# A change to a kernel

A Trainium2 kernel in raw Bass. Each change is traced through the code before it is run; then its result is given, and at the end why.

## The kernel

This version passes the check below. Parts that the changes do not touch are left out, as marked.

~~~python
import numpy as np
from contextlib import ExitStack
import concourse.bass as bass
from concourse import mybir
F32 = mybir.dt.float32
BF16 = mybir.dt.bfloat16
I32 = mybir.dt.int32
ALU = mybir.AluOpType
ACT = mybir.ActivationFunctionType
AX = mybir.AxisListType
NB, S, D = 4, 512, 128
NT = NB * S // 128
H, DH = 16, 8
C0 = 10000.0
MAGIC = 12582912.0
NEG = -3.0e38
CH2 = 26
CH3 = 36
class Queues:
    def __init__(self, nc, ctx):
        self.nc, self.ctx = nc, ctx
        self.names = ("pe", "dve", "act", "pool", "sp")
        self.sem = {n: ctx.enter_context(nc.semaphore("q_" + n)) for n in self.names}
# ... lines 24 to 26 left out
    def _waits(self, en, deps):
# ... lines 28 to 40 left out
        for key, (sem, val) in need.items():
            if self.seen[en].get(key, 0) < val:
                self.seen[en][key] = val
                out.append((sem, val))
        return out
    def _put(self, en, fn, deps, inc):
        waits = self._waits(en, deps)
        def go(e):
            for sem, val in waits:
                e.wait_ge(sem, val)
            ins = fn(e)
            if inc is not None:
                ins.then_inc(*inc)
        self.todo[en].append(go)
    def last(self, en):
        return (en, self.sem[en], self.count[en]) if self.count[en] else None
    def op(self, en, fn, *deps):
        self.count[en] += 1
        self._put(en, fn, deps, (self.sem[en], 1))
# ... lines 60 to 62 left out
    def group(self, name):
        return [name, self.ctx.enter_context(self.nc.semaphore("d_" + name)), 0]
    def dma(self, en, grp, out, in_, *deps, **kw):
        grp[2] += 16
        self._put(en, lambda e: e.dma_start(out, in_, **kw), deps, (grp[1], 16))
        return (grp[0], grp[1], grp[2])
# ... lines 69 to 98 left out
def build(nc, ctx, T, out):
    q = Queues(nc, ctx)
    def sb(name, shape, dt=F32):
        return ctx.enter_context(nc.sbuf_tensor(name, shape, dt))
    def dve(fn, *deps, chain=True):
        return q.op("dve", fn, *deps, q.last("dve") if chain else None)
    def act(fn, *deps, chain=True):
        return q.op("act", fn, *deps, q.last("act") if chain else None)
    def pool(fn, *deps, chain=True):
        return q.op("pool", fn, *deps, q.last("pool") if chain else None)
    def pe(fn, *deps):
        return q.op("pe", fn, *deps)
    def peq(fn, *deps):
        q.quiet("pe", fn, *deps)
    def mm(o, l, r, st=True, sp=True):
        return lambda e: e.matmul(o, l, r, start=st, stop=sp)
    def copy(en, o, i, *deps, chain=True):
        if en == "act":
            return act(lambda e: e.copy(o, i), *deps, chain=chain)
        if en == "pool":
            return pool(lambda e: e.tensor_copy(o, i), *deps, chain=chain)
        return dve(lambda e: e.tensor_copy(o, i), *deps, chain=chain)
    def tt(o, a, b, op, *deps, chain=True):
        return dve(lambda e: e.tensor_tensor(o, a, b, op), *deps, chain=chain)
    def ts(o, a, s1, s2, op0, op1, *deps, chain=True):
        if op1 is None:
            return dve(lambda e: e.tensor_scalar(o, a, s1, None, op0), *deps, chain=chain)
        return dve(lambda e: e.tensor_scalar(o, a, s1, s2, op0, op1), *deps, chain=chain)
    def stt(o, a, s, b, op0, op1, *deps, chain=True):
        return dve(lambda e: e.scalar_tensor_tensor(out=o, in0=a, scalar=s, in1=b, op0=op0, op1=op1),
                   *deps, chain=chain)
    def actf(o, i, f, *deps, chain=True, **kw):
        return act(lambda e: e.activation(o, i, f, **kw), *deps, chain=chain)
    X = sb("X", [128, NT, D])
    XN = sb("XN", [128, NT, D])
    XT = sb("XT", [128, NB * S])
    YT = XN[:, :, :].rearrange("p n d -> p (n d)")
    RA = sb("RA", [128, 22528])
    RB = sb("RB", [128, 13824])
    PR = [RA[:, 12288 + 2048 * i:12288 + 2048 * i + 2048].rearrange("p (a k) -> p a k", a=4) for i in range(5)]
    identb = sb("identb", [128, 128], BF16)
# ... lines 140 to 143 left out
    QK = sb("QK", [128, 2, 512])
    parts = sb("parts", [128, 3, 2, 512], BF16)
    Vs = sb("Vs", [128, 2, 4, 168])
    V9 = Vs[:, :, :, 0:144].rearrange("p u k (h s) -> p u k h s", s=9)
    OT4 = sb("OT4", [128, 512])
# ... lines 149 to 154 stand in the diff
    ident = sb("ident", [128, 128])
    st = sb("st", [128, NT, 6])
    mv = sb("mv", [128, NT, 2])
    sd = sb("sd", [128, NT])
    rs = sb("rs", [128, NT])
    W4 = sb("W4", [128, 4, 128])
    W5 = sb("W5", [128, 3, 128])
    wsm = sb("wsm", [128, 512])
    bsm = sb("bsm", [128, 96])
    row1 = sb("row1", [1, 768])
    wT = sb("wT", [128, 512])
    PS = ctx.enter_context(nc.psum_tensor("PS", [128, 8, 512], F32))
# ... lines 167 to 176 stand in the diff
    wdn = wsm[:, 0:32]
    U1 = wsm[:, 32:64]
    U2 = wsm[:, 64:192].rearrange("p (c r) -> p c r", c=4)
# ... lines 180 to 182 left out
    Wuk = W5[0:32, 0, :]
    Wuv = W5[0:32, 1, :]
    V2 = W5[0:32, 2, :]
# ... lines 186 to 192 stand in the diff
    q.dma("sp", g_w0, b1c, T["L0_ffn_b1"].rearrange("(c p) -> p c", p=128), allow_slow_non_contiguous=True)
    t_w0 = q.dma("sp", g_w0, b2c, T["L0_ffn_b2"].rearrange("(p c) -> p c", c=1))
    Dk = RB[:, 0:2048].rearrange("p (a k) -> p a k", a=4)
# ... lines 196 to 206 stand in the diff
        for n in range(NT):
            dve(lambda e, n=n: e.bn_stats(st[:, n, :], src[:, n, :]), deps, chain=False)
        t = q.last("dve")
# ... lines 210 to 214 left out
    def norm(src, dst, deps):
        t = stats(src, deps)
        toks = []
        for n in range(NT):
            toks.append(ts(dst[:, n, :], src[:, n, :], mv[:, n, 0:1], rs[:, n:n + 1], ALU.subtract, ALU.mult, t, chain=False))
        return toks
    def transpose4(bk, srcs, deps):
        for j, s in enumerate(srcs):
            fn = lambda e, j=j, s=s: e.transpose(bank[bk][0:s.shape[-1], j * 128:j * 128 + s.shape[0]], s, ident[0:s.shape[0], 0:s.shape[0]])
            if j == len(srcs) - 1:
                t = pe(fn, deps, free[bk], t_c)
            else:
                peq(fn, deps, free[bk], t_c)
        return t
    def to_features(src, dst, toks, more=None):
        res = []
        for i in range(4):
            bk = 4 + i
            t = transpose4(bk, [src[:, 4 * i + j, :] for j in range(4)], toks[4 * i:4 * i + 4])
            t = copy("act" if i % 2 else "dve", dst[:, 512 * i:512 * i + 512], bank[bk], t, more, chain=False)
# ... lines 235 to 245 stand in the diff
    scm = [nc.dram_tensor(f"scm{i}", (3, 4, 512), BF16, kind="Internal").ap() for i in range(32)]
    def split_to_dram(layer, b, toks):
        g1 = q.group(f"s{layer * 4 + b}")
# ... lines 249 to 252 left out
        if layer < 2:
            t_w = q.dma("sp", g1, scr[layer * 4 + b], parts[:, :, :, :], t)
        else:
            for g in range(16):
                t_w = q.dma("sp", g1, scr3[b][:, :, :, :, g, :].rearrange("d c w h t -> d (c w h) t"),
# ... lines 258 to 260 left out
    def stack(layer, n, t_w, wait_buf):
        b, u = n // 4, n % 4
        g2 = g_stk[u]
        for c in range(9):
            for w in range(2):
# ... lines 266 to 270 left out
                t_r = q.dma("sp", g2, stk[8 * c:8 * c + 8, u, w, :, :], src, t_w, wait_buf)
        if layer:
            t_r = q.dma("sp", g2, stk[72:75, u, 1, :, :], d_ones, t_ones, wait_buf)
        return t_r
    def spin(g):
        try:
            next(g)
            return True
        except StopIteration:
            return False
    def value_group(st, b, hg, finish):
        t1 = copy("act", OT4[:, :], bank[st["pvb"]], st["pv"], st.get("ot4"), chain=False)
# ... lines 283 to 287 left out
        t2 = dve(lambda e: e.reciprocal(rl[:, :, :], v[:, :, :, 8]), t, st.get("rl"), chain=False)
        o = Otok[:, :, 32 * hg:32 * hg + 32].rearrange("p a (h d) -> p a h d", d=8)
        for a in range(4):
            t3 = tt(o[:, a, :, :], v[:, a, :, 0:8], rl[:, a, :].unsqueeze(2).broadcast_to([128, 4, 8]), ALU.mult, t2, st.get("otok"), chain=False)
        st["rl"] = t3
        free[7] = [t3]
# ... lines 294 to 302 left out
        free[7] = [t]
        yield
        for x in finish(b, t, st):
            yield
    turns = [0]
# ... lines 308 to 315 stand in the diff
        p_free = [[begin] for _ in range(3)]
        y_free = [None, None]
        nm_free = {}
# ... lines 319 to 323 left out
        total = 64
# ... lines 325 to 327 left out
        def value_matmuls(g, slots):
            b = g // 4
            for kt in range(4):
                for j in range(4):
                    n = 4 * g + j
                    fn = mm(bank[st["pvb"]][32 * j:32 * j + 32, :], Vs[:, b % 2, kt, 9 * (n % 16):9 * (n % 16) + 32], slots(n)[:, kt, :], kt == 0, kt == 3)
# ... lines 334 to 410 left out
        def rowmax(n, qt):
            u, h = unit(n)
            g = n // 4
            bk = turn()
# ... lines 415 to 429 left out
        def stage2(n, k):
            for i in range(4):
                if n < total:
# ... lines 433 to 442 stand in the diff
                if st.get("tw") is not old:
                    written[b] = st["tw"]
                yield
            written[b] = st["tw"]
            vready[b] = st["tv"]
# ... lines 448 to 458 stand in the diff
                if n % 16 == max(1, lag - 2) and n // 16 + 1 < 4:
                    loading.append(load(n // 16 + 1))
                u = n // 4 + 1
                if n % 4 == 0 and u < 16:
                    ready[u] = stack(lidx, u, written[u // 4], [st_free.get(u - 4), begin])
            (stage0 if layer == 0 else stage2)(n, k)
            if k >= 4 and k % 4 == 0 and k <= total:
# ... lines 466 to 473 stand in the diff
                        gs.remove(g)
        while running:
# ... lines 476 to 481 stand in the diff
    def bs(b):
        return slice(512 * b, 512 * b + 512)
# ... lines 484 to 487 left out
    for b in range(4):
        t = pe(mm(bank[0][0:32, :], U1, XT[:, bs(b)]), xt[b], t_w0, free[0])
        tp = copy("dve", R[0:32, :], bank[0][0:32, :], t, tprev)
        free[0] = [tp]
# ... lines 492 to 501 left out
        free[3] = [t]
        t2 = copy("dve", OT4[0:32, :], R[32:64, :], t, tprev)
# ... lines 504 to 506 left out
        free[0] = [t]
    y0 = t
    def prep0(b, st):
        buf, w_v = b % 2, st.get(("v", b % 2))
        sc = float(np.float32(1.0) / (np.sqrt(np.float32(128.0)) + np.float32(1e-8)))
        t = pe(mm(bank[7], W4[:, 0, :], XT[:, bs(b)]), xt[b], t_c, free[7])
        t1 = act(lambda e: e.mul(QK[:, 0, :], bank[7], sc), t, st.get("qk"))
        free[7] = [t1]
        yield
        t = pe(mm(bank[7], W4[:, 1, :], XT[:, bs(b)]), t_wkv, free[7])
        t2 = copy("act", R[:, :], bank[7], t, st.get("r"), tprev)
        free[7] = [t2]
# ... lines 519 to 521 left out
        t2 = copy("act", lat, bank[7][0:32, :], t, st.get("lat"))
        free[7] = [t2]
        yield
        t = pe(mm(bank[7], Wuk, lat), t2, free[7])
        t3 = copy("act", QK[:, 1, :], bank[7], t)
        free[7] = [t3]
# ... lines 528 to 534 left out
        free[7] = [tv]
# ... lines 536 to 538 left out
    def finish0(b, dep, state):
        t = pe(mm(bank[7], W4[:, 3, :], OTf[:, :]), dep, free[7])
        state["otf"] = t
        t = tt(fin[:, :], bank[7], YT[:, bs(b)], ALU.add, t, state.get("fin"))
        free[7] = [t]
        yield
# ... lines 545 to 551 stand in the diff
    dve_end0 = q.last("dve")
    g_w1 = q.group("w1")
# ... lines 554 to 583 left out
    tn = norm(X, XN, [xdone])
# ... lines 585 to 588 left out
        bk = 4 + i
        t = transpose4(bk, [XM[:, 4 * i + j, :] for j in range(4)], tn2[4 * i:4 * i + 4])
        t = ts(XT[:, bs(i)], bank[bk], gam, bet, ALU.mult, ALU.add, t, t_w1)
        free[bk] = [t]
# ... lines 593 to 596 left out
    free[0] = [t_wt1]
# ... lines 598 to 601 left out
    SC = RA[:, 16400:16432].rearrange("p (u k) -> p u k", u=2)
# ... lines 603 to 623 left out
        sc = SC[:, t_ % 2, :]
        t1 = dve(lambda e, t_=t_, sc=sc: e.tensor_tensor_scan(
            sc, RA[:, 16 * t_:16 * t_ + 16], RA[:, 8192 + 16 * t_:8192 + 16 * t_ + 16], 0.0, ALU.mult, ALU.subtract),
            ta, tcp, t_in, chain=False)
# ... lines 628 to 654 left out
    for r, dst in ((wg_r, wgT), (wu_r, wuT)):
        t = transpose4(0, [r[:, c, :] for c in range(3)], [t_])
        t = copy("act", dst, bank[0][:, 0:352], t)
        free[0] = [t]
# ... lines 659 to 661 left out
    free[0] = [t_wq]
# ... lines 663 to 665 left out
    for b in range(4):
# ... lines 667 to 689 left out
        t = tt(fin[:, :], bank[6], ys, ALU.subtract, t, t_rec)
        free[6] = [t]
# ... lines 692 to 706 stand in the diff
    q.dma("sp", g_w2a, rw[:, 32:33], T["L2_ffn_sh_gate_w"])
    bas = W5
    for i, n in enumerate("qkv"):
# ... lines 710 to 713 left out
    for i, n in enumerate("qkvo"):
        q.dma("sp", g_w2a, ph[:, 32 * i:32 * i + 32], T["L2_attn_phase_" + n], pe1)
        t_w2a = q.dma("sp", g_w2a, am[:, 32 * i:32 * i + 32], T["L2_attn_amp_" + n])
    tn = norm(X, XN, [x1])
    xt = to_features(XN, XT, tn)
# ... lines 719 to 736 left out
    tp = transpose4(0, [am[:, 0:96], am[:, 96:128]], [t])
    copy("dve", wT2[:, :], bank[0][0:96, 0:128], tp)
    t_wt2 = copy("dve", woT2[:, :], bank[0][0:32, 128:256], tp)
    tp = transpose4(1, [bas[0:96, 0, :], bas[0:32, 1, :]], [t_w2a])
# ... lines 741 to 753 stand in the diff
        M8 = LG[:, 1920:2048].rearrange("p (n e) -> p n e", n=16)
        ex = 8 - k
        for n in range(16):
            t = pe(mm(bank[2][:, 33 * (n % 8):33 * (n % 8) + ncol], XT[:, 128 * n:128 * n + 128], w), wdeps, xt, free[2])
            if n % 8 == 7:
                t = copy("dve", L[:, n - 7:n + 1, 0:ncol], bank[2][:, 0:264].rearrange("p (n e) -> p n e", n=8)[:, :, 0:ncol], t, prior)
# ... lines 760 to 765 stand in the diff
        mxv = M8[:, :, 0:1]
        t = dve(lambda e: e.memset(M8[:, :, k:8], NEG))
        for n in range(16):
# ... lines 769 to 863 stand in the diff
        t = pe(mm(bank[7][0:96, :], baT2[:, 0:96], XT[:, bs(b)]), xt[b], t_wt2, free[7])
        t0 = copy("act", resT[:, :], bank[7][0:96, :], t, st.get("res"))
        free[7] = [t0]
        yield
        t = pe(mm(bank[7], wT2[0:32, :], resT[0:32, :]), t0, free[7])
        t1 = act(lambda e: e.mul(QK[:, 0, :], bank[7], DH ** -0.5), t, st.get("qk"))
        free[7] = [t1]
        yield
        t = pe(mm(bank[7], wT2[32:64, :], resT[32:64, :]), free[7])
        t3 = copy("act", QK[:, 1, :], bank[7], t)
        free[7] = [t3]
# ... lines 875 to 881 left out
        free[7] = [tv]
        st["tv"] = tv
    x2 = []
    def finish2(b, dep, state):
        t = pe(mm(bank[7][0:32, :], baT2[:, 96:128], OTf[:, :]), dep, free[7])
        state["otf"] = t
        t = copy("dve", lat, bank[7][0:32, :], t, state.get("lat"))
        free[7] = [t]
# ... lines 890 to 912 stand in the diff
        q.dma("sp", g_w3a, W4[:, i, :], T["L3_attn_w" + n], pe2b, dve2b)
    brow = row1[:, 0:512]
    for i, n in enumerate("qkv"):
# ... lines 916 to 934 stand in the diff
    rtm = RA[:, 22272:22528]
    br3 = row1[:, 512:768]
    ones = R[0:1, :]
    t_on = pool(lambda e: e.memset(ones, 1.0), pe2b)
    tp = transpose4(0, [W4[:, i, :] for i in range(4)], [t_w3a])
    copy("dve", fin[:, 0:256], bank[0][:, 0:256], tp)
    t = copy("dve", wT[:, 256:512], bank[0][:, 256:512], tp)
    free[0] = [t]
    def rope(dst, src, np_):
# ... lines 944 to 949 left out
        tt(t4, im, sb_, ALU.mult)
        tt(d4[:, :, :, 0], re, cb, ALU.mult)
        tt(d4[:, :, :, 0], d4[:, :, :, 0], t4, ALU.subtract)
# ... lines 953 to 979 stand in the diff
        for w in range(2):
            peq(mm(bank[7], wr3[:, w, :], XT[:, bs(b)], True, False), xt[b], t_wr, t_on, free[7])
            t = pe(mm(bank[7], br3[:, 128 * w:128 * w + 128], ones[:, :], False, True))
            sc = 1.0 / float(np.float32(np.sqrt(8))) if w == 0 else 1.0
            t1 = act(lambda e, w=w, sc=sc: e.mul(QK[:, w, :], bank[7], sc), t, st.get("qk"))
# ... lines 985 to 994 left out
        first = True
# ... lines 996 to 998 left out
        free[7] = [q.last("dve"), q.last("act")]
        st["tv"] = [q.last("dve"), q.last("act")]
    x3 = []
# ... lines 1002 to 1015 stand in the diff
    q.wait_only("sp", t)
    block = ctx.enter_context(nc.Block())
    q.run(block)
_INS = ['L0_attn_x', 'L0_attn_Wq', 'L0_attn_Wk', 'L0_attn_Wv', 'L0_attn_Wo', 'L0_attn_W_down_kv', 'L0_attn_W_up_k',
# ... lines 1020 to 1025 left out
        'L3_attn_wv', 'L3_attn_bv', 'L3_attn_wo', 'L3_attn_bo', 'L3_attn_rot_cos', 'L3_attn_rot_sin', 'L3_ffn_Wg',
        'L3_ffn_W1', 'L3_ffn_b1', 'L3_ffn_W11', 'L3_ffn_b11', 'L3_ffn_W2', 'L3_ffn_b2', 'L3_ffn_Ws1', 'L3_ffn_bs1',
        'L3_ffn_Ws11', 'L3_ffn_bs11', 'L3_ffn_Ws2', 'L3_ffn_bs2']
# ... lines 1029 to 1039 stand in the diff
    from concourse import mybir as _mybir
    from concourse.bass_utils import run_bass_kernel_spmd as _run
    nc = _bacc.Bacc("TRN2", target_bir_lowering=False, num_devices=1)
# ... lines 1043 to 1054 left out
~~~

## The check

Each version is built for the chip and then run in the instruction-level simulator with its race detector on. The run must end, and the outputs must be finite and agree with the reference within bounds. A version can fail by a data race, a semaphore race, a deadlock, NaN or inf, wrong values, a read of memory that it has not written, or a refusal by the build. The simulator fills memory that was never written with NaN and refuses most reads of bytes that still belong to an earlier tile.

## Change 1, to the kernel above

~~~diff
--- before.py
+++ after.py
@@ -149,6 +149,7 @@
     Otok = sb("Otok", [128, 4, 128])
     OTf = sb("OTf", [128, 512])
     R = sb("R", [128, 512])
+    fin = sb("fin", [128, 512])
     rl = sb("rl", [128, 4, 4])
     mx = sb("mx", [128, 4, 4])
     nm = sb("nm", [128, 4, 4])
@@ -167,10 +168,13 @@
     bank = [PS[:, i, :] for i in range(8)]
     free = [[] for _ in range(8)]
     stk = RA[:, 0:8192].bitcast(BF16).rearrange("p (u w h t) -> p u w h t", u=4, w=2, h=4)
+    irow = wsm[0:1, 352:448]
     g_x = q.group("x")
     t_x = q.dma("sp", g_x, X[:, :, :], T["L0_attn_x"].rearrange("b s d -> (b s) d").rearrange("(n p) d -> p n d", p=128))
     g_c = q.group("c")
     q.dma("sp", g_c, ident[:, :], T["k_ident"])
+    q.dma("sp", g_c, OTf[:, 0:128], T["k_tri"])
+    q.dma("sp", g_c, irow[:, :], T["k_iota"])
     for i, n in enumerate(("Wq", "Wk", "Wv", "Wo")):
         t_c = q.dma("sp", g_c, W4[:, i, :], T["L0_attn_" + n])
     g_w0 = q.group("w0")
@@ -186,7 +190,7 @@
     q.dma("sp", g_w0, Wuk, T["L0_attn_W_up_k"])
     q.dma("sp", g_w0, Wuv, T["L0_attn_W_up_v"])
     q.dma("sp", g_w0, V2, T["L0_ffn_V2"])
-    V1 = OTf[0:32, :]
+    V1 = fin[0:32, :]
     q.dma("sp", g_w0, V1, T["L0_ffn_V1"])
     b1c = bsm[:, 0:4]
     b2c = bsm[:, 4:5]
@@ -196,11 +200,21 @@
     Y = RB[:, 2048:4096].rearrange("p (u j k) -> p u j k", u=2, j=2)
     g_d = q.group("dec")
     t_dec = q.dma("sp", g_d, Dk, T["k_decay"].rearrange("(a p) k -> p a k", p=128))
+    t_tri = pool(lambda e: e.tensor_copy(trib[:, :], OTf[:, 0:128]), t_c)
     t_ib = pool(lambda e: e.tensor_copy(identb[:, :], ident[:, :]), t_c)
-    oneb = sb("oneb", [128, 48], BF16)
-    t_ones = pool(lambda e: e.memset(oneb[:, :], 1.0))
+    oneb = sb("oneb", [128, 128], BF16)
+    trib = sb("trib", [128, 128], BF16)
+    t_on1 = pool(lambda e: e.memset(oneb[:, :], 1.0))
     d_ones = nc.dram_tensor("d_ones", (3, 4, 512), BF16, kind="Internal").ap()
-    t_ones = q.dma("sp", q.group("ones"), d_ones.rearrange("c h t -> (c h t)").rearrange("(p k) -> p k", p=128), oneb[:, :], t_ones)
+    t_ones = q.dma("sp", q.group("ones"), d_ones.rearrange("c h t -> (c h t)").rearrange("(p k) -> p k", p=128), oneb[:, 0:48], t_on1)
+    NT2, NT3 = 96, 48
+    xd = [nc.dram_tensor(f"xd{i}", (n * 128, 128), F32, kind="Internal").ap() for i, n in enumerate((NT2, NT3))]
+    yd = [nc.dram_tensor(f"yd{i}", (n * 128, 128), F32, kind="Internal").ap() for i, n in enumerate((NT2, NT3))]
+    t_zo = pool(lambda e: e.memset(Otok[:, :, :], 0.0))
+    g_z = q.group("z")
+    for d, n in zip(xd, (NT2, NT3)):
+        for i in range(0, n, 4):
+            t_zero = q.dma("sp", g_z, d[128 * i:128 * i + 512, :].rearrange("(p r) d -> p (r d)", p=128), Otok[:, :, :].rearrange("p a d -> p (a d)"), t_zo)
     t_vz = pool(lambda e: e.memset(Vs[:, :, :, :], 0.0))
     t_vo = pool(lambda e: e.memset(V9[:, :, :, :, 8], 1.0), t_vz)
     def stats(src, deps):
@@ -235,11 +249,14 @@
             free[bk] = [t]
             res.append(t)
         return res
+    xl = [[] for _ in range(NT)]
     def back_to_x(b, src, dep, bk):
         t = transpose4(bk, [src[:, 128 * j:128 * j + 128] for j in range(4)], [dep])
         xv = X[:, 4 * b:4 * b + 4, :].rearrange("p n d -> p (n d)")
-        t2 = tt(xv, bank[bk], xv, ALU.add, t)
+        t2 = tt(xv, bank[bk], xv, ALU.add, t, xl[4 * b:4 * b + 4])
         free[bk] = [t2]
+        for j in range(4):
+            xl[4 * b + j] = [t2]
         return t, t2
     scr = [nc.dram_tensor(f"scr{i}", (128, 3, 2, 512), BF16, kind="Internal").ap() for i in range(8)]
     scr3 = [nc.dram_tensor(f"scr3{i}", (8, 3, 2, 16, 16, 32), BF16, kind="Internal").ap() for i in range(4)]
@@ -308,8 +325,8 @@
     def turn():
         turns[0] = 6 - turns[0]
         return turns[0]
-    def attention(layer, prep, finish, begin, moe=None, steps=0):
-        st = {"layer": layer, "pvb": 6 if layer == 0 else 7}
+    def attention(layer, prep, finish, begin, moe=None, rate=0.0):
+        st = {"layer": layer, "pvb": 6 if layer == 0 else 7, "otok": t_zero, "otf": t_tri}
         st_free = {}
         slot_free = [[begin] for _ in range(6)]
         pt_slot = [RB[:, 4096 + 2048 * i:4096 + 2048 * i + 2048].rearrange("p (a k) -> p a k", a=4) for i in range(4)] + PR[3:5]
@@ -433,10 +450,12 @@
                     rowmax(n, i)
                 if 0 <= k < total:
                     weights(k, i)
-                advance((4 * n + i + 1) / (4.0 * (total + 6)))
-        def advance(share):
-            while st["steps"] < share * steps and spin(moe):
-                st["steps"] += 1
+                advance(rate)
+        def advance(n):
+            st["credit"] += n
+            while st["credit"] >= 1.0:
+                st["credit"] -= 1.0
+                spin(moe)
         def load(b):
             old = st.get("tw")
             for x in prep(b, st):
@@ -448,11 +467,10 @@
         lag = 2 if layer == 0 else 8
         nslot = 6 if layer == 0 else 5
         slots = (lambda n: pt_slot[n % 6]) if layer == 0 else (lambda n: PR[n % 5])
-        st["steps"] = 0
+        st["credit"] = 0.0
         for x in load(0):
             pass
         ready[0] = stack(lidx, 0, written[0], begin)
-        advance(0.06)
         for n in range(total + lag + 2):
             k = n - lag
             if n < total:
@@ -466,8 +484,6 @@
                 t = value_matmuls(k // 4 - 1, slots)
                 for j in range(4):
                     slot_free[(k - 4 + j) % nslot] = [t]
-            if k == total:
-                advance(2.0)
             for gs in (loading, running):
                 for g in list(gs):
                     if not spin(g):
@@ -476,6 +492,8 @@
             for g in list(running):
                 if not spin(g):
                     running.remove(g)
+        while moe is not None and spin(moe):
+            pass
     tn = norm(X, XN, [t_x])
     xt = to_features(XN, XT, tn)
     t_wkv = tt(W4[:, 1, :], W4[:, 1, :], W4[:, 2, :], ALU.add, t_c)
@@ -545,7 +563,6 @@
         t, t2 = back_to_x(b, fin, t, 7)
         state["fin"] = t
         xdone.append(t2)
-    fin = sb("fin", [128, 512])
     attention(0, prep0, finish0, y0)
     pe_end0 = q.last("pe")
     act_end0 = q.last("act")
@@ -692,15 +709,16 @@
         back_to_x(b, fin, t, 7)
     x1 = q.last("dve")
     pe1, act1, dve1 = q.last("pe"), q.last("act"), q.last("dve")
-    w2g = RB[:, 0:3328]
-    w2u = RB[:, 3328:6656]
-    w2d = RB[:, 6656:9984].rearrange("p (c k) -> p c k", c=CH2)
+    w2gu = RB[:, 0:6144].rearrange("p (e i) -> p e i", e=32)
+    s2gu = RB[:, 6144:6656]
+    w2d = RB[0:96, 6656:10752].rearrange("p (e k) -> p e k", e=32)
+    s2d = RB[:, 10752:11008].rearrange("p (c k) -> p c k", c=2)
     g_w2 = q.group("w2")
-    for dst, n, shn in ((w2g, "w_gate", "sh_gate"), (w2u, "w_up", "sh_up")):
-        q.dma("sp", g_w2, dst[:, 0:3072].rearrange("p (e i) -> p e i", e=32), T["L2_ffn_" + n].rearrange("e h i -> h e i"), pe1, act1, dve1)
-        q.dma("sp", g_w2, dst[:, 3072:3328], T["L2_ffn_" + shn])
-    q.dma("sp", g_w2, w2d[:, 0:24, :], T["L2_ffn_w_down"].rearrange("e i h -> (e i) h").rearrange("(c p) h -> p c h", p=128))
-    t_w2 = q.dma("sp", g_w2, w2d[:, 24:26, :], T["L2_ffn_sh_down"].rearrange("(c p) h -> p c h", p=128))
+    for i, (n, shn) in enumerate((("w_gate", "sh_gate"), ("w_up", "sh_up"))):
+        q.dma("sp", g_w2, w2gu[:, :, 96 * i:96 * i + 96], T["L2_ffn_" + n].rearrange("e h i -> h e i"), pe1, act1, dve1)
+        q.dma("sp", g_w2, s2gu[:, 256 * i:256 * i + 256], T["L2_ffn_" + shn])
+    q.dma("sp", g_w2, w2d, T["L2_ffn_w_down"].rearrange("e i h -> i e h"))
+    t_w2 = q.dma("sp", g_w2, s2d, T["L2_ffn_sh_down"].rearrange("(c p) h -> p c h", p=128))
     g_w2a = q.group("w2a")
     rw = wsm[:, 0:33]
     q.dma("sp", g_w2a, rw[:, 0:32], T["L2_ffn_router_w"], pe1)
@@ -741,13 +759,27 @@
     copy("dve", baT2[:, 0:96], bank[1][:, 0:96], tp)
     t_wt2 = copy("dve", baT2[:, 96:128], bank[1][:, 128:160], tp)
     free[0] = free[1] = [t_wt2]
-    RTb = RA[:, 8192:9216].bitcast(BF16)
-    th_ = RA[:, 9216:10240].rearrange("p (a k) -> p a k", k=512)
-    ac_ = RA[:, 10240:11264].rearrange("p (a k) -> p a k", k=512)
+    IDX = RA[:, 8192:8256].bitcast(I32).rearrange("p (n j) -> p n j", j=4)
+    WJ = RA[:, 8256:8320].rearrange("p (n j) -> p n j", j=4)
+    TE = RA[0:1, 8320:8416].bitcast(I32)
+    SG = RA[:, 8416:8432]
+    XG = RA[:, 8448:8832].rearrange("p (u k) -> p u k", u=3)
+    XGT = RA[:, 8832:9088].rearrange("p (u k) -> p u k", u=2)
+    HB = RA[:, 9088:9856].rearrange("p (u k) -> p u k", u=3)
+    HT = RA[:, 9856:10368].rearrange("p (u c k) -> p u c k", u=2, c=2)
+    YO = RA[:, 10368:10752].rearrange("p (u k) -> p u k", u=3)
+    BI = RA[0:54, 10752:11008].bitcast(BF16)
+    SELB = RA[0:54, 11008:12160].bitcast(BF16)
     LG = RA[:, 12288:14336]
     RT = RA[0:33, 14336:14848]
-    EP = RA[:, 14848:15640].bitcast(BF16)
-    def routing(ne, k, w, ncol, wdeps, xt, prior, extra, bias):
+    VS = RA[:, 14848:15360]
+    EQ = RA[:, 15360:15872]
+    MB = RA[:, 15872:16128].bitcast(BF16)
+    MC = RA[:, 16128:16416].bitcast(BF16)
+    CN = RA[:, 16416:16544].rearrange("p (u e) -> p u e", u=4)
+    CM = RA[0:1, 16640:19712]
+    V8 = RA[:, 19712:19840].rearrange("p (n e) -> p n e", n=16)
+    def routing(ne, k, w, ncol, ntile, wdeps, xt, prior, extra):
         L = LG[:, 0:16 * 40].rearrange("p (n e) -> p n e", n=16)
         E = LG[:, 640:640 + 16 * 36].rearrange("p (n e) -> p n e", n=16)
         M = LG[:, 1280:1280 + 16 * 40].rearrange("p (n e) -> p n e", n=16)
@@ -760,6 +792,7 @@
                 free[2] = [t]
         if ncol > ne:
             t = actf(E[:, :, ne], L[:, :, ne], ACT.Sigmoid, t)
+            ts(SG[:, :], E[:, :, ne], 0.5, None, ALU.mult, None, t)
         t = dve(lambda e: e.memset(L[:, :, ne:ne + ex], NEG), t)
         for n in range(16):
             t = dve(lambda e, n=n: e.max(M8[:, n, :], L[:, n, 0:ne + ex]), chain=(n == 0))
@@ -769,95 +802,195 @@
             t = dve(lambda e, n=n: e.match_replace(M[:, n, 0:ne + ex], M8[:, n, :], L[:, n, 0:ne + ex], 3.0e38), chain=(n == 0))
         tt(M[:, :, 0:ne], L[:, :, 0:ne], M[:, :, 0:ne], ALU.not_equal)
         t = tt(L[:, :, 0:ne], L[:, :, 0:ne], mxv.broadcast_to([128, 16, ne]), ALU.subtract)
-        t = actf(E[:, :, 0:ne], L[:, :, 0:ne], ACT.Exp, t)
-        tt(E[:, :, 0:ne], E[:, :, 0:ne], M[:, :, 0:ne], ALU.mult, t)
-        dve(lambda e: e.tensor_reduce(sd[:, :], E[:, :, 0:ne], AX.X, ALU.add))
+        t_e = actf(E[:, :, 0:ne], L[:, :, 0:ne], ACT.Exp, t)
+        m3 = M[:, :, 0:ne]
+        mb = MB[:, 0:16 * ne]
+        mb3 = mb.rearrange("p (n e) -> p n e", e=ne)
+        mc = MC[:, 0:17 * ne]
+        copy("dve", mb3, m3)
+        dve(lambda e: e.memset(mc[:, 0:ne], 0.0))
+        for n in range(16):
+            t = tt(mc[:, ne * (n + 1):ne * (n + 2)], mc[:, ne * n:ne * (n + 1)], mb[:, ne * n:ne * (n + 1)], ALU.add)
+        pe(mm(bank[2][:, 0:16 * ne], trib[:, :], mb, True, False), t, t_tri, free[2])
+        t_r = pe(mm(bank[2][:, 0:16 * ne], oneb[:, :], mc[:, 0:16 * ne], False, True), t_on1)
+        t = pe(mm(bank[3][:, 0:ne], oneb[:, :], mc[:, 16 * ne:17 * ne]), free[3])
+        til, inc, bas_, on_ = [CN[:, i, 0:ne] for i in range(4)]
+        t = ts(til, bank[3][:, 0:ne], 1.0 / 128.0, 0.49609375, ALU.mult, ALU.add, t)
+        free[3] = [t]
+        ts(til, til, MAGIC, None, ALU.add, None)
+        ts(til, til, MAGIC, None, ALU.subtract, None)
+        dve(lambda e: e.memset(on_, 1.0))
+        dve(lambda e: e.tensor_tensor_scan(inc, on_, til, 0.0, ALU.mult, ALU.add))
+        tt(bas_, inc, til, ALU.subtract)
+        ts(bas_, bas_, 128.0, 1.0, ALU.mult, ALU.add)
+        vs = VS[:, 0:16 * ne].rearrange("p (n e) -> p n e", e=ne)
+        t = tt(vs, bank[2][:, 0:16 * ne].rearrange("p (n e) -> p n e", e=ne), bas_.unsqueeze(1).broadcast_to([128, 16, ne]), ALU.add, t_r)
+        free[2] = [t]
+        t = tt(vs, vs, m3, ALU.mult)
+        for n in range(16):
+            dve(lambda e, n=n: e.max(V8[:, n, :], vs[:, n, :]), t, chain=False)
+        ts(EQ[:, 0:16 * k].rearrange("p (n j) -> p n j", j=k), V8[:, :, 0:k], -1.0, None, ALU.add, None)
+        t_ix = copy("dve", IDX[:, :, 0:k], EQ[:, 0:16 * k].rearrange("p (n j) -> p n j", j=k))
+        cm = CM[:, 0:ntile * ne].rearrange("p (i e) -> p i e", e=ne)
+        tt(cm, irow[0:1, 0:ntile].unsqueeze(2).broadcast_to([1, ntile, ne]), inc[0:1, :].unsqueeze(1).broadcast_to([1, ntile, ne]), ALU.is_ge)
+        dve(lambda e: e.tensor_reduce(EQ[0:1, 0:ntile], cm, AX.X, ALU.add))
+        ts(EQ[0:1, 0:ntile], EQ[0:1, 0:ntile], float(ne - 1), None, ALU.min, None)
+        t_te = copy("dve", TE[:, 0:ntile], EQ[0:1, 0:ntile])
+        ev = E[:, :, 0:ne]
+        tt(ev, ev, m3, ALU.mult, t_e)
+        dve(lambda e: e.tensor_reduce(sd[:, :], ev, AX.X, ALU.add))
         dve(lambda e: e.reciprocal(rs[:, :], sd[:, :]))
-        t = tt(E[:, :, 0:ne], E[:, :, 0:ne], rs[:, :].unsqueeze(2).broadcast_to([128, 16, ne]), ALU.mult)
+        t_w = tt(ev, ev, rs[:, :].unsqueeze(2).broadcast_to([128, 16, ne]), ALU.mult)
+        eq = EQ[:, 0:16 * ne].rearrange("p (n e) -> p n e", e=ne)
+        for j in range(k):
+            tt(eq, vs, V8[:, :, j:j + 1].broadcast_to([128, 16, ne]), ALU.is_equal)
+            tt(eq, eq, ev, ALU.mult)
+            dve(lambda e, j=j: e.tensor_reduce(WJ[:, :, j], eq, AX.X, ALU.add))
+        t = ts(WJ[:, :, 0:k], WJ[:, :, 0:k], 0.5, None, ALU.mult, None)
         if extra is not None:
             for i in range(4):
-                t2 = transpose4(2 + i % 2, [E[:, 4 * i + j, 0:ncol] for j in range(4)], [t])
-                t2 = copy("act", RT[0:ncol, :], bank[2 + i % 2][0:ncol, :], t2, q.last("pe"))
+                t2 = transpose4(2 + i % 2, [E[:, 4 * i + j, 0:ne] for j in range(4)], [t_w])
+                t2 = copy("act", RT[0:ne, :], bank[2 + i % 2][0:ne, :], t2, q.last("pe"))
                 free[2 + i % 2] = [t2]
-                t2 = pe(mm(bank[4], extra, RT[0:ncol, :]), t2, free[4])
-                t2 = ts(YT[:, bs(i)], bank[4], bias, None, ALU.add, None, t2, xt)
-                free[4] = [t2]
-        ev = E[:, :, 0:ncol]
-        lv = L[:, :, 0:ncol]
-        pv = EP[:, 0:48 * ncol].rearrange("p (n c e) -> p n c e", n=16, c=3)
-        ts(ev, ev, 0.5, None, ALU.mult, None, q.last("pe"))
-        copy("dve", pv[:, :, 0, :], ev)
-        tt(lv, ev, pv[:, :, 0, :], ALU.subtract)
-        copy("dve", pv[:, :, 1, :], lv)
-        t = tt(pv[:, :, 2, :], lv, pv[:, :, 1, :], ALU.subtract)
-        for i in range(4):
-            bk = 2 + i % 2
-            o = bank[bk].bitcast(BF16)[0:3 * ncol, 0:512]
-            for j in range(4):
-                t2 = pe(lambda e, i=i, j=j, o=o: e.transpose(o[:, 128 * j:128 * j + 128], EP[:, 3 * ncol * (4 * i + j):3 * ncol * (4 * i + j) + 3 * ncol], identb[:, :]), t, free[bk], t_ib)
-            t2 = copy("act", RTb[0:3 * ncol, bs(i)], o, t2)
-            free[bk] = [t2]
-        return t2
-    def experts(nch, wg, wu, wd, sel, ncol, gated, bg, bu, first, deps, ydep, y):
-        fr_a = [None, None]
-        fr_t = [None, None]
-        for b in range(4):
-            back = {}
-            for i in range(nch + 1):
-                if i < nch:
-                    u = i % 2
-                    cs = slice(128 * i, 128 * i + 128)
-                    bg_ = 2 + 2 * u
-                    tg = pe(mm(bank[bg_], wg[:, cs], XT[:, bs(b)]), deps, free[bg_])
-                    kw = {} if bg is None else {"bias": bg[:, i:i + 1]}
-                    t_th = actf(th_[:, u, :], bank[bg_], ACT.Tanh, tg, fr_t[u], chain=False, scale=0.5, **kw)
-                    yield
-                    tu = pe(mm(bank[3], wu[:, cs], XT[:, bs(b)]), free[3])
-                    yield
-                    dst = ac_[:, u, :]
-                    t = tu
-                    if gated(i):
-                        bc = turn()
-                        tc = pe(mm(bank[bc], sel(i), RTb[0:3 * ncol, bs(b)]), free[bc])
-                        t = copy("act", dst, bank[bc], tc, fr_a[u], chain=False)
-                        free[bc] = [t]
-                        yield
-                        if bu is None:
-                            t = tt(dst, bank[3], dst, ALU.mult, tu, t, chain=False)
-                        else:
-                            t = stt(dst, bank[3], bu[:, i:i + 1], dst, ALU.add, ALU.mult, tu, t, chain=False)
-                    else:
-                        yield
-                        t = ts(dst, bank[3], bu[:, i:i + 1], 0.5, ALU.add, ALU.mult, tu, fr_a[u], chain=False)
-                    free[3] = [t]
-                    if bg is None:
-                        t = tt(dst, bank[bg_], dst, ALU.mult, t, tg, t_th, chain=False)
-                    else:
-                        t = stt(dst, bank[bg_], bg2(i), dst, ALU.add, ALU.mult, t, tg, t_th, chain=False)
-                    free[bg_] = [t, t_th]
-                    t = stt(dst, th_[:, u, :], 1.0, dst, ALU.add, ALU.mult, t, chain=False)
-                    fr_t[u] = t
-                    back[i] = t
-                if i >= 1:
-                    k = i - 1
-                    fr_a[k % 2] = t = pe(mm(bank[5], wd[:, k, :], ac_[:, k % 2, :], k == 0, k == nch - 1), back[k], free[5])
-                    if k == nch - 1:
-                        if first:
-                            t = copy("dve", YT[:, bs(b)], bank[5], t, ydep)
-                        else:
-                            t = tt(YT[:, bs(b)], bank[5], YT[:, bs(b)], ALU.add, t, ydep)
-                        free[5] = [t]
-                        y.append(t)
+                for j in range(4):
+                    n = 4 * i + j
+                    peq(mm(bank[4][:, 128 * j:128 * j + 128], RT[0:ne, 128 * j:128 * j + 128], extra[0], True, False), t2, free[4])
+                    t3 = pe(mm(bank[4][:, 128 * j:128 * j + 128], extra[1], extra[2], False, True), extra[3])
+                xv = X[:, 4 * i:4 * i + 4, :].rearrange("p n d -> p (n d)")
+                t3 = tt(xv, bank[4], xv, ALU.add, t3, xl[4 * i:4 * i + 4])
+                free[4] = [t3]
+                for j in range(4):
+                    xl[4 * i + j] = [t3]
+        return [t_ix, t_te, t]
+    g_sc = q.group("sc")
+    g_xg = [q.group(f"xg{i}") for i in range(3)]
+    g_yo = [q.group(f"yo{i}") for i in range(3)]
+    g_ga = [q.group(f"ga{i}") for i in range(6)]
+    def scatter(d, n, j, *deps):
+        g_sc[2] += 16
+        q._put("pool", lambda e: e.indirect_dma_start(d, bass.IndirectOffsetOnAxis(ap=IDX[:, n, j:j + 1], axis=0), XN[:, n, :], None),
+               deps, (g_sc[1], 16))
+        return (g_sc[0], g_sc[1], g_sc[2])
+    def gather(g, o, d, n, j, *deps):
+        g[2] += 16
+        q._put("pool", lambda e: e.indirect_dma_start(o, None, d, bass.IndirectOffsetOnAxis(ap=IDX[:, n, j:j + 1], axis=0)),
+               deps, (g[1], 16))
+        return (g[0], g[1], g[2])
+    def experts(lx, k, ntile, ff, gu, dn, shared, gate, bias, t_r, deps):
+        t_ix, t_te, t_wj = t_r
+        nsh = len(shared)
+        items = shared + list(range(ntile))
+        xg_free, xgt_free, hb_free, ht_free, yo_free = [None] * 3, [None] * 2, [None] * 3, [None] * 2, [None] * 3
+        xg_t, hb_t, vals = {}, {}, {}
+        sc = [(n, j) for n in range(16) for j in range(k)]
+        t_sc = [None]
+        stores = []
+        def rows(i):
+            if i < len(items) and i >= nsh:
+                r = i - nsh
+                xg_t[i] = q.dma("sp", g_xg[i % 3], XG[:, i % 3, :], xd[lx][128 * r:128 * r + 128, :], t_sc[0], xg_free[i % 3])
+        def turned(i):
+            if i >= len(items) or i < nsh:
+                return
+            t = pe(lambda e: e.transpose(bank[2][:, 0:128], XG[:, i % 3, :], ident[:, :]), xg_t[i], free[2])
+            xg_free[i % 3] = t
+            t = copy("act", XGT[:, i % 2, :], bank[2][:, 0:128], t, xgt_free[i % 2], chain=False)
+            free[2] = [t]
+            xg_t[i] = t
+        def hidden(i):
+            if i >= len(items):
+                return
+            bk = 3 + i % 2
+            if i < nsh:
+                n, wgu, f, be = items[i][0], items[i][1], items[i][2], items[i][4]
+                lhs = XT[:, 128 * n:128 * n + 128]
+                t = pe(mm(bank[bk][:, 0:2 * f], lhs, wgu, True, bias is None), deps, free[bk])
+                if bias is not None:
+                    t = pe(mm(bank[bk][:, 0:2 * f], SELB[:, 128 * be:128 * be + 128], BI[:, :], False, True))
+            else:
+                f = ff
+                lhs = XGT[:, i % 2, :]
+                def first(e):
+                    vals[i] = e.value_load(TE[0:1, i - nsh:i - nsh + 1], min_val=0, max_val=31 if lx == 0 else 15)
+                    return e.matmul(bank[bk][:, 0:2 * f], lhs, gu(vals[i]), start=True, stop=bias is None)
+                t = pe(first, deps, t_te, xg_t[i], free[bk])
+                if bias is not None:
+                    t = pe(lambda e: e.matmul(bank[bk][:, 0:2 * f], SELB[:, bass.ds(vals[i] * 128, 128)], BI[:, :], start=False, stop=True))
+                xgt_free[i % 2] = t
+            h = HB[:, i % 3, 0:f]
+            t1 = actf(h, bank[bk][:, 0:f], ACT.Tanh, t, hb_free[i % 3], chain=False, scale=0.5)
+            t2 = stt(h, h, 1.0, bank[bk][:, 0:f], ALU.add, ALU.mult, t1, chain=False)
+            t2 = tt(h, h, bank[bk][:, f:2 * f], ALU.mult, t2, chain=False)
+            free[bk] = [t1, t2]
+            hb_t[i] = t2
+        def hturned(i):
+            f = items[i][2] if i < nsh else ff
+            m = min(f, 128)
+            for c in range(0, f, 128):
+                fn = lambda e, c=c: e.transpose(bank[2][0:m, c:c + 128], HB[:, i % 3, c:c + m], ident[:, :])
+                t = pe(fn, hb_t[i], free[2])
+            hb_free[i % 3] = t
+            nc_ = (f + 127) // 128
+            t = copy("act", HT[0:m, i % 2, 0:nc_, :], bank[2][0:m, 0:128 * nc_].rearrange("p (c k) -> p c k", k=128), t, ht_free[i % 2], chain=False)
+            free[2] = [t]
+            hb_t[i] = t
+        def down(i):
+            f = items[i][2] if i < nsh else ff
+            m = min(f, 128)
+            nc_ = (f + 127) // 128
+            for c in range(nc_):
+                if i < nsh:
+                    fn = mm(bank[5][:, 0:128], HT[0:m, i % 2, c, :], items[i][3][c], c == 0, c == nc_ - 1)
+                else:
+                    def fn(e, c=c):
+                        return e.matmul(bank[5][:, 0:128], HT[0:m, i % 2, c, :], dn(vals[i], c), start=c == 0, stop=c == nc_ - 1)
+                t = pe(fn, hb_t[i], free[5])
+            ht_free[i % 2] = t
+            if i < nsh:
+                n = items[i][0]
+                t = stt(X[:, n, :], bank[5][:, 0:128], gate(n), X[:, n, :], ALU.mult, ALU.add, t, xl[n], chain=False)
+                xl[n] = [t]
+            else:
+                r = i - nsh
+                t = copy("dve", YO[:, i % 3, :], bank[5][:, 0:128], t, yo_free[i % 3], chain=False)
+                yo_free[i % 3] = q.dma("sp", g_yo[i % 3], yd[lx][128 * r:128 * r + 128, :], YO[:, i % 3, :], t)
+            free[5] = [t]
+        hidden(0)
+        yield
+        for i in range(len(items)):
+            for _ in range(-(-len(sc) // max(1, nsh - 3 - i)) if i < nsh - 3 else len(sc)):
+                t_sc[0] = scatter(xd[lx], *sc.pop(0), t_ix, t_zero, deps)
+            if i == nsh - 2:
+                rows(nsh)
+            rows(i + 2)
+            turned(i + 1)
+            yield
+            hidden(i + 1)
+            yield
+            hturned(i)
+            yield
+            down(i)
+            yield
+        bufs = [XG[:, i, :] for i in range(3)] + [YO[:, i, :] for i in range(3)]
+        buf_free = [[xg_free, yo_free]] * 6
+        n_ = 0
+        for n in range(16):
+            for j in range(k):
+                u = n_ % 6
+                t = gather(g_ga[u], bufs[u], yd[lx], n, j, buf_free[u])
+                t = stt(X[:, n, :], bufs[u], WJ[:, n, j:j + 1], X[:, n, :], ALU.mult, ALU.add, t, t_wj, xl[n], chain=False)
+                xl[n] = [t]
+                buf_free[u] = t
+                n_ += 1
                 yield
-    sel2f = RA[:, 15640:15640 + 3328]
-    sel2 = RB[:, 9984:9984 + 1664].bitcast(BF16)
-    g_sel2 = q.group("sel2")
-    t_sel2 = q.dma("sp", g_sel2, sel2f[0:99, :], T["k_sel2"], dve1, act1, pe1)
-    t_sel2 = copy("pool", sel2[0:99, :], sel2f[0:99, :], t_sel2)
-    t_rt = routing(32, 4, rw, 33, [t_w2a], xt, [pe1], None, None)
-    y2 = []
-    moe2 = experts(CH2, w2g, w2u, w2d, lambda i: sel2[0:99, 128 * i:128 * i + 128], 33, lambda i: True, None, None, True,
-                   [t_w2, t_sel2, t_rt, xt], [xt], y2)
+    for n in range(16):
+        xl[n] = [tn[n]]
+    t_r = routing(32, 4, rw, 33, NT2, [t_w2a], xt, [pe1], None)
+    shared2 = [(n, s2gu, 256, [s2d[:, c, :] for c in range(2)], None) for n in range(16)]
+    w2gf = RB[:, 0:6144]
+    w2df = RB[0:96, 6656:10752]
+    moe2 = experts(0, 4, NT2, 96, lambda v: w2gf[:, bass.ds(v * 192, 192)], lambda v, c: w2df[:, bass.ds(v * 128, 128)],
+                   shared2, lambda n: SG[:, n:n + 1], None, t_r, [t_w2, xt, tn])
     resT = R[0:96, :]
     def prep2(b, st):
         buf, w_v = b % 2, st.get(("v", b % 2))
@@ -890,23 +1023,22 @@
         yield
         t = pe(mm(bank[7], woT2[:, :], lat), t, free[7])
         state["lat"] = t
-        t = tt(fin[:, :], bank[7], YT[:, bs(b)], ALU.add, t, y2[b], state.get("fin"))
+        t = copy("act", fin[:, :], bank[7], t, state.get("fin"))
         free[7] = [t]
         yield
         t, t2 = back_to_x(b, fin, t, 7)
         state["fin"] = t
         x2.append(t2)
-    attention(2, prep2, finish2, [q.last(n) for n in ("pe", "dve", "act", "pool")], moe2, 4 * (4 * CH2 + 1))
+    attention(2, prep2, finish2, [q.last(n) for n in ("pe", "dve", "act", "pool")], moe2, 2.0)
     pe2 = q.last("pe")
-    w3g = RB[:, 0:4608]
-    w3u = RB[:, 4608:9216]
-    w3d = RB[:, 9216:13824].rearrange("p (c k) -> p c k", c=CH3)
+    w3gu = RB[:, 0:9216].rearrange("p (e i) -> p e i", e=18)
+    w3d = RB[:, 9216:13824].rearrange("p (c k) -> p c k", k=128)
     g_w3 = q.group("w3")
-    for dst, n, shn in ((w3g, "W1", "Ws1"), (w3u, "W11", "Ws11")):
-        q.dma("act", g_w3, dst[:, 0:4096].rearrange("p (e i) -> p e i", e=16), T["L3_ffn_" + n].rearrange("e h i -> h e i"), pe2)
-        q.dma("act", g_w3, dst[:, 4096:4608], T["L3_ffn_" + shn], pe2)
-    q.dma("act", g_w3, w3d[:, 0:32, :], T["L3_ffn_W2"].rearrange("e i h -> (e i) h").rearrange("(c p) h -> p c h", p=128), pe2)
-    t_w3 = q.dma("act", g_w3, w3d[:, 32:36, :], T["L3_ffn_Ws2"].rearrange("(c p) h -> p c h", p=128), pe2)
+    for i, (n, shn) in enumerate((("W1", "Ws1"), ("W11", "Ws11"))):
+        q.dma("act", g_w3, w3gu[:, 16:18, 256 * i:256 * i + 256], T["L3_ffn_" + shn].rearrange("h (s i) -> h s i", s=2), pe2)
+        q.dma("act", g_w3, w3gu[:, 0:16, 256 * i:256 * i + 256], T["L3_ffn_" + n].rearrange("e h i -> h e i"), pe2)
+    q.dma("act", g_w3, w3d[:, 32:36, :], T["L3_ffn_Ws2"].rearrange("(c p) h -> p c h", p=128), pe2)
+    t_w3 = q.dma("act", g_w3, w3d[:, 0:32, :], T["L3_ffn_W2"].rearrange("e i h -> (e i) h").rearrange("(c p) h -> p c h", p=128), pe2)
     pe2b, act2b, dve2b = q.last("pe"), q.last("act"), q.last("dve")
     g_w3a = q.group("w3a")
     for i, n in enumerate("qkvo"):
@@ -916,19 +1048,33 @@
         q.dma("sp", g_w3a, brow[:, 128 * i:128 * i + 128], T["L3_attn_b" + n].rearrange("(p c) -> p c", p=1))
     wg3 = wsm[:, 64:80]
     q.dma("sp", g_w3a, wg3, T["L3_ffn_Wg"], pe2b)
-    b3g, b3u = wsm[:, 96:132], wsm[:, 132:168]
+    BFt = RA[0:18, 19840:20352]
+    BPt = RA[0:18, 20352:21120].bitcast(BF16).rearrange("p (c k) -> p c k", c=3)
+    SLt = RA[0:54, 14336:16640]
+    beg3 = [pe2b, act2b, dve2b, q.last("pool")]
+    g_b3 = q.group("b3")
     for c, n in enumerate(("1", "11")):
-        q.dma("sp", g_w3a, W5[0:32, c, :], T["L3_ffn_b" + n].rearrange("e (u h) -> (e u) h", u=2), pe2b)
-        q.dma("sp", g_w3a, W5[32:36, c, :], T["L3_ffn_bs" + n].rearrange("(c p) -> c p", p=128), pe2b)
+        q.dma("sp", g_b3, BFt[0:16, 256 * c:256 * c + 256], T["L3_ffn_b" + n], beg3)
+        q.dma("sp", g_b3, BFt[16:18, 256 * c:256 * c + 256], T["L3_ffn_bs" + n].rearrange("(s i) -> s i", s=2), beg3)
+    t_b3 = q.dma("sp", g_b3, SLt, T["k_sel3"], beg3)
+    t = pool(lambda e: e.tensor_copy(BPt[:, 0, :], BFt[:, :]), t_b3)
+    t = pool(lambda e: e.tensor_tensor(BFt[:, :], BFt[:, :], BPt[:, 0, :], ALU.subtract), t)
+    t = pool(lambda e: e.tensor_copy(BPt[:, 1, :], BFt[:, :]), t)
+    t = pool(lambda e: e.tensor_tensor(BPt[:, 2, :], BFt[:, :], BPt[:, 1, :], ALU.subtract), t)
+    t_sl = pool(lambda e: e.tensor_copy(SELB[:, :], SLt[:, :]), t_b3)
+    d_b3 = nc.dram_tensor("d_b3", (3, 18, 512), BF16, kind="Internal").ap()
+    g_b3b = q.group("b3b")
+    t = q.dma("sp", g_b3b, d_b3.rearrange("c e k -> e c k"), BPt[:, :, :], t)
+    t_b3 = q.dma("sp", g_b3b, BI, d_b3.rearrange("c e k -> (c e) k"), t)
     b2w = W5[0:16, 2, :]
     q.dma("sp", g_w3a, b2w, T["L3_ffn_b2"], pe2b)
-    bo_, bs2_ = bsm[:, 16:17], bsm[:, 17:18]
-    q.dma("sp", g_w3a, bo_, T["L3_attn_bo"].rearrange("(p c) -> p c", c=1))
-    q.dma("sp", g_w3a, bs2_, T["L3_ffn_bs2"].rearrange("(p c) -> p c", c=1))
+    bo_, bs2_ = wsm[0:1, 96:224], wsm[0:1, 224:352]
+    q.dma("sp", g_w3a, bo_, T["L3_attn_bo"].rearrange("(p c) -> p c", p=1))
+    q.dma("sp", g_w3a, bs2_, T["L3_ffn_bs2"].rearrange("(p c) -> p c", p=1))
     rc, rsn = bsm[:, 20:24], bsm[:, 24:28]
     q.dma("sp", g_w3a, rc, T["L3_attn_rot_cos"][511:512, :].broadcast_to([128, 4]))
     t_w3a = q.dma("sp", g_w3a, rsn, T["L3_attn_rot_sin"][511:512, :].broadcast_to([128, 4]))
-    tn = norm(X, XN, [x2])
+    tn = norm(X, XN, [xl])
     xt = to_features(XN, XT, tn)
     wT3 = wT[:, 256:512].rearrange("p (c k) -> p c k", c=2)
     wr3 = wT[:, 0:256].rearrange("p (c k) -> p c k", c=2)
@@ -953,27 +1099,17 @@
         tt(t4, im, cb, ALU.mult)
         tt(d4[:, :, :, 1], re, sb_, ALU.mult)
         return tt(d4[:, :, :, 1], d4[:, :, :, 1], t4, ALU.add)
-    tp = transpose4(1, [W5[0:36, c, :] for c in range(2)], [t_w3a])
-    copy("dve", b3g, bank[1][:, 0:36], tp)
-    t_b3 = copy("dve", b3u, bank[1][:, 128:164], tp)
-    free[1] = [t_b3]
     rope(wT[:, 0:256], fin[:, 0:256], 128)
     t_wr = rope(br3, brow[:, 0:256], 1)
-    bsum = bsm[:, 30:31]
-    t_bs = tt(bsum, bo_, bs2_, ALU.add)
-    b3h = wsm[:, 168:204]
-    t_b3 = ts(b3h, b3g, 0.5, None, ALU.mult, None, t_b3)
-    def bg2(i):
-        return b3g[:, i:i + 1]
-    sel3f = RA[:, 15640:15640 + 2048]
-    sel3 = RA[:, 11264:12288].bitcast(BF16)
-    g_sel3 = q.group("sel3")
-    t_sel3 = q.dma("sp", g_sel3, sel3f[0:48, :], T["k_sel3"], pe2b, dve2b, act2b)
-    t_sel3 = copy("pool", sel3[0:48, :], sel3f[0:48, :], t_sel3)
-    t_rt = routing(16, 2, wg3, 16, [t_w3a], xt, [pe2b], b2w, bsum)
-    y3 = []
-    moe3 = experts(CH3, w3g, w3u, w3d, lambda i: sel3[0:48, 128 * (i // 2):128 * (i // 2) + 128], 16, lambda i: i < 32, b3h, b3u, False,
-                   [t_w3, t_sel3, t_rt, xt, t_bs, t_b3], [xt], y3)
+    t_bs = tt(bo_, bo_, bs2_, ALU.add)
+    for n in range(16):
+        xl[n] = [tn[n]]
+    t_r = routing(16, 2, wg3, 16, NT3, [t_w3a], xt, [pe2b, t_sl], (b2w, ones[:, 0:128], bo_, [t_on, t_bs]))
+    shared3 = [(n, w3gu[:, 16 + s_, :], 256, [w3d[:, 32 + 2 * s_ + c, :] for c in range(2)], 16 + s_) for n in range(16) for s_ in range(2)]
+    w3gf = RB[:, 0:9216]
+    w3df = RB[:, 9216:13824]
+    moe3 = experts(1, 2, NT3, 256, lambda v: w3gf[:, bass.ds(v * 512, 512)], lambda v, c: w3df[:, bass.ds(v * 256 + 128 * c, 128)],
+                   shared3, lambda n: 0.5, True, t_r, [t_w3, t_b3, t_sl, xt, tn])
     def prep3(b, st):
         buf, w_v = b % 2, st.get(("v", b % 2))
         t1 = None
@@ -1002,14 +1138,14 @@
     def finish3(b, dep, state):
         t = pe(mm(bank[7], wT3[:, 1, :], OTf[:, :]), dep, free[7])
         state["otf"] = t
-        t = tt(fin[:, :], bank[7], YT[:, bs(b)], ALU.add, t, y3[b], state.get("fin"))
+        t = copy("act", fin[:, :], bank[7], t, state.get("fin"))
         free[7] = [t]
         yield
         t, t2 = back_to_x(b, fin, t, 7)
         state["fin"] = t
         x3.append(t2)
-    attention(3, prep3, finish3, [q.last(n) for n in ("pe", "dve", "act", "pool")], moe3, 4 * (4 * CH3 + 1))
-    return store(q, nc, ctx, out, X, [x3])
+    attention(3, prep3, finish3, [q.last(n) for n in ("pe", "dve", "act", "pool")], moe3, 1.6)
+    return store(q, nc, ctx, out, X, [xl])
 def store(q, nc, ctx, out, X, deps):
     g = q.group("out")
     t = q.dma("sp", g, out.rearrange("b s d -> (b s) d").rearrange("(n p) d -> p n d", p=128), X[:, :, :], deps)
@@ -1029,11 +1165,10 @@
 def constants():
     i = np.arange(S, dtype=np.float32)
     decay = np.exp(np.float32(-0.01 * 0.01) * np.abs(i[:, None] - i[None, :])).astype(np.float32)
-    r = np.arange(CH2 * 128)
-    sel2 = (np.minimum(r // 96, 32)[None, :] == np.arange(99)[:, None] % 33).astype(np.float32)
-    r = np.arange(16 * 128)
-    sel3 = ((r // 128)[None, :] == np.arange(48)[:, None] % 16).astype(np.float32)
-    return {"k_ident": np.eye(128, dtype=np.float32), "k_decay": decay, "k_sel2": sel2, "k_sel3": sel3}
+    sel3 = (np.arange(18 * 128)[None, :] // 128 == np.arange(54)[:, None] % 18).astype(np.float32)
+    tri = np.triu(np.ones((128, 128), np.float32), 1)
+    iota = np.arange(96, dtype=np.float32)[None, :]
+    return {"k_ident": np.eye(128, dtype=np.float32), "k_decay": decay, "k_tri": tri, "k_iota": iota, "k_sel3": sel3}
 def kernel(**inputs):
     import numpy as _np
     import concourse.bacc as _bacc
~~~

### Trace

1. Hunks in order.
- `fin` is allocated earlier; `V1` moves from `OTf` to `fin`.
- `irow = wsm[0:1, 352:448]`; `k_tri` goes into `OTf[:, 0:128]` and `k_iota` into `irow`, both on `g_c`.
- New Pool ops `t_tri`, `t_zo`; the `oneb` memset is now `t_on1`; new `trib`; `oneb` widens; DRAM `xd`, `yd`; `xd` is zeroed from `Otok` on `g_z`.
- `xl` tokens for `X` tiles; `back_to_x` waits on them.
- `attention`: credit pacing, seeds `"otok": t_zero`, `"otf": t_tri`, final drain of `moe`.
- New layer-2 weight layout in `RB`; new views in `RA[8192:19840]`.
- `routing`: rank matmuls in banks 2 and 3, `IDX`, `TE`, `WJ`; the extra term goes to `X` through bank 4.
- `experts` rewritten: scatter, `rows`, `turned`, `hidden`, `hturned`, `down`, gather; banks 2 to 5; groups `g_sc`, `g_xg`, `g_yo`, `g_ga`.
- `finish2` and `finish3` copy on ACT; layer-3 weights, bias parts, `SELB`, `BI`; constants.

2. Name order. The `t_tri` lambda names `trib` before `trib = sb(...)`. `_put` only appends `go`, which runs at `q.run(block)`, so the name is bound by then. `sc.pop(0)`: layer 2 has nsh=16 and 64 entries; i=0 pops ceil(64/13)=5 and i=12 pops the remainder (divisor 1). From i=13, `len(sc)` is 0. Layer 3 has nsh=32 and 32 entries and empties by i=28. No empty pop occurs.

3. Staging buffers. `t_tri` waits `t_c`, the full count of `g_c` (7 DMAs, 112). `OTf` and `Otok` are handed on through the seeds; `value_group` shows `st.get("otok")`, while the reader of `"otf"` is left out. `V1` in `fin`: `finish0` writes `fin` after a later PE token `t`, and the Trainium skill (PSUM) states that matmuls complete in program order, which covers the earlier `V1` readers. `irow` lies beyond `U2` (ends 192) and `bs2_` (ends 352). Whether layer 1 uses `wsm` stands in left-out lines.

4. Counts and bounds. Layer 2: 2048×4 = 8192 rows are 64 full tiles plus at most 32 partial ones, so NT2 = 96 suffices. Layer 3: 32+16 = 48. `til` = count/128 + 0.49609 rounds 0 to 0, 1 to 1, 128 to 1, 129 to 2, which is the ceiling. `CM` holds 96×32 = 3072 = 19712−16640. `mc` needs 17×32 = 544 of 576 bf16. `vs` carries +1, `V8` picks the k largest, and −1 gives the row. All of `xd` is zeroed and every `yd` tile is stored, so gathers read written rows.

5. `rows` and `g_xg`. At i=14 the lines `if i == nsh - 2: rows(nsh)` and `rows(i + 2)` both load item 16 into `XG[:, 1, :]` (16 % 3 = 1). Both wait only on `t_sc[0]` (already met after the first) and `xg_free[1]`, which is None. Nothing lies between the two DMAs. The Trainium skill (DMA: Bandwidth & Descriptors) states that DMAs through the same queue are not ordered in their writes. Two writes to the same SBUF bytes are therefore unordered: a write-write race, though with equal data. `turned(16)` waits for 32 on `g_xg[1]`, the full count, so the reader is sound. Layer 3 repeats this at i=30 on slot 32 % 3 = 2.

6. Bank 2 between `turned` and `hturned`. Each waits `free[2]`, the ACT copy of the other. In `hturned` with f=256 both transposes wait the same `free[2]`, and the copy waits the last one. That chain closes. `XGT[:, i % 2]` is guarded by `xgt_free`, and `HT` by `ht_free`.

7. Banks 3 and 4. `hidden` runs PE, then ACT `t1`, then DVE `t2` waiting `t1`, then `tt` waiting `t2`; `free[bk] = [t1, t2]`. ACT and DVE never overlap on the bank. `HB` reuse waits `hb_free`, the PE transpose that itself waited the last DVE write. Bank 5: `free[5] = [t]` is the DVE consumer in both branches.

8. `SG` and `WJ`. `SG` is written by a chained `ts` in `routing`. It is read by `stt(..., gate(n), ..., chain=False)` with waits `t` (PE) and `xl[n] = [tn[n]]`. Is it ordered? `hidden(0)` waits `deps`, not `t_r`, but it waits `free[3]`, the DVE `til` op, chained after the `SG` write. `down` follows on PE in order, so the path exists. In `routing`, `memset(L[:, :, ne:ne+ex])` waits the sigmoid `t`. The `max` loop with `chain=(n == 0)` is unchanged. `ts(EQ, V8...)` chains on the last `max` of sixteen, the pattern `stats` already uses. `WJ` is covered by `t_wj`.

9. `X` updates. `xl[n]` chains `down`, gather-`stt`, `back_to_x` and the bank-4 add; the first link is `tn[n]`, the norm read. `norm(X, XN, [xl])` and `store` take all of them. The removed `y2[b]`/`y3[b]` waits go with `YT`, which is no longer read there.

10. `XN` rewrite in layer 3. The scatters read `XN` and end at `g_sc` 1024. `rows` waits on that count, PE follows, and the DVE `xl` tokens follow PE. The rewrite is ordered through that chain. The scatters all share `g_sc`, and only the final count is awaited, since `t_sc[0]` is last set at i=12 before `rows` at i=14. The scatter destinations are distinct rows of `xd`; how the detector treats the whole-tensor destination `d` is not given, and the Trainium skill does not say.

11. Gathers. `buf_free = [[xg_free, yo_free]]` holds the last PE transposes and the last store on each `g_yo` group. Earlier stores in a group precede through `yo_free`, so the first six gathers wait for all of `yd`. Later gathers wait their own `stt`, on the same Pool queue. Each `g_ga[u]` has one DMA in flight. In layer 3, `XG` and `YO` reuse follows `beg3` and `xl` through PE and DVE.

12. `g_b3b`. The second DMA waits 16, then `t_b3` is 32, so the waits are unambiguous. `SLt` overlaps `RT`, `VS` and `CN`; `routing` passes `t_sl` in `prior` to its first DVE copy, and the ACT write of `RT` follows `t_w`. `RA[19840:21120]` lies in `PR[3..4]`, guarded by `beg3` before and by `q.last("pool")` in `begin` after. The `d_b3` store reads `BPt`; attention 3 does not name `t_b3` in `begin`; `hidden(0)` does, later on PE. That is a possible second race, distant in program position.

13. Legality. `value_load` on PE, register slices on moving operands and, in layer 3, `SELB[:, bass.ds(...)]` as the stationary operand are new. Whether the builder accepts them, and has registers for 144 loads, is not printed. SBUF grows by about 0.4 KiB per partition, as `fin` existed already. Pool touches no PSUM, and no DVE op takes two PSUM inputs.

14. Weighing. The doubled load in step 5 occurs on every schedule, in layer 2, with no wait between the two writes. It comes before the possible `BPt` conflict of step 12. A refusal over the register operands would come earlier still, but no printed line shows one. The values would agree with the reference, so a pass remains possible if the detector orders same-queue DMA writes. The forecast is a data race on `XG[:, 1, :]`.

Verdict before the run: it fails with a data race (chance of passing: 36 in 100).

### Result

The version failed with a data race.

~~~text
RaceCondition: Single-core race (core 0)
WRITE(RA) without proper synchronization with prior op WRITE(RA) that updates d_xg1 to 16, but this WRITE only waited on d_xg1 >= 0. Both are SDMA packets (numbered per (queue, engine) ring, over the whole run, in the order their producers registered them): prior is packets on HWDGE queue of SP (qSPDynamicHW) engines 0,1,2,3,4,5,6,7,8,9,10,11,12,13,14,15 (#440 on engine 0); current is packets on HWDGE queue of SP (qSPDynamicHW) engines 0,1,2,3,4,5,6,7,8,9,10,11,12,13,14,15 (#441 on engine 0): same ring (engine 0), but no packet from #440 up to (not including) #441 carries DMB or WB, and a bit  [cut]
Prior Instruction I-25474 :  SP DMACopy wait:S[d_sc]>=1024 out=[dt.float32@RA_set+8576:[[22528, 128], [1, 128]]] in=[dt.float32@xd0_set:[[128, 128], [1, 128]]] queue=qSPDynamicHW mode=Copy oob_is_err=True cce_op=AluOpType.bypass single_packet=False ant_dge_precooked=True  update:S[d_xg1]+=16
Current Instruction I-25475 :  SP DMACopy out=[dt.float32@RA_set+8576:[[22528, 128], [1, 128]]] in=[dt.float32@xd0_set:[[128, 128], [1, 128]]] queue=qSPDynamicHW mode=Copy oob_is_err=True cce_op=AluOpType.bypass single_packet=False ant_dge_precooked=True  update:S[d_xg1]+=16
~~~

## Trying a fix

Step 5 found it. The message's I-25474, with `d_sc` at 1024, is the `rows(nsh)` load, and I-25475, without a wait, is `rows(i + 2)`. Both fill `RA` from 8576, which is `XG[:, 1, :]`. One load per item must remain, so the special case goes, for both layers.

~~~diff
--- before.py
+++ after.py
@@ -961,6 +961,4 @@
             for _ in range(-(-len(sc) // max(1, nsh - 3 - i)) if i < nsh - 3 else len(sc)):
                 t_sc[0] = scatter(xd[lx], *sc.pop(0), t_ix, t_zero, deps)
-            if i == nsh - 2:
-                rows(nsh)
             rows(i + 2)
             turned(i + 1)
~~~

Each routed item is now loaded once, by `rows(i + 2)`, and a slot's next load waits for the transpose that read it. The scatters are all issued by i = nsh - 4, so the first load still waits for the full `d_sc`. `d_xg1` loses one increment, and its tokens are counted in the same helper. The gathers, register slices and layer 3 lie behind the first race and could still hide a fault, but their printed waits close. Chance of passing: 70 in 100.

The patched version passed the check.

The pass confirms that the doubled load was the only fault the check met on its way to the end; the patched version was not run on a chip. The patch cures it: each routed item has one load, no wait is added, and neither an overlap nor a part of the change is given up. The same deletion mends layer 3 (i = 30, slot 2), which no run tested alone.

## Why change 1 failed

The rule comes from the Trainium skill (DMA: Bandwidth & Descriptors): on one queue a later descriptor may finish its write before an earlier one, and only the completion semaphore orders them. Before the change these lines did not exist, so nothing there needed ordering.

Only the checker objects. By the code, both DMAs write identical bytes from a source that the scatters have finished, and the reader waited for the full 32 (chip not run).

The trace in hindsight. Step 5 decided it, with the right slot, waits and rule.

Step 12's "possible second race" on `BPt` is not one. The `BI` load makes SP wait for 16 on `g_b3b`, the end of the `d_b3` store. SP issues the `t_w3a` DMA after that, PE waits `t_w3a`, and `begin` holds `q.last("pe")`. The patched version keeps these lines.

That pass also settles, for the build and the detector, step 13 (register operands, 144 loads) and step 10 (whole-tensor scatter destination). The message settles step 14's doubt: same-queue writes are not taken as ordered. Step 3 rested on left-out lines, among them the `"otf"` reader and those of layer 1.

To carry over. When a software-pipelined loop has a priming call beside a look-ahead call such as `rows(i + 2)`, run the boundary trip by hand and check that no item is loaded twice into one slot. Two DMAs that write the same bytes from SP's queue need a completion-semaphore wait between them, even though it is one queue.
